# A change to a kernel

A Trainium2 kernel in raw Bass for eight cores. Each change is traced through the code before it is run; then its result is given, and at the end why.

## The inputs

From the reference program:

~~~python
kernel_name = 'mk_seq_postln_d1_jaxref_1024_dd55cb'
def setup_inputs(seed: int = 0):
    np.random.seed(seed)
    _w = jnp.asarray
    def _L0_attn_setup():
        import jax, jax.numpy as jnp
        import numpy as np
        B, S, HID = (2, 2048, 1024)
        NH, NKV, D = (16, 4, 64)
        SCALE = 1.0 / np.sqrt(D).astype(np.float32)
        SOFTCAP = 30.0
        WINDOW = 1024
        NEG = -1e+30
        key = jax.random.key(seed)
        kx, kq, kk, kv, ko = jax.random.split(key, 5)
        std = 0.02
        return {'x': jax.random.normal(kx, (B, S, HID), jnp.float32), 'Wq': jax.random.normal(kq, (NH * D, HID), jnp.float32) * std, 'Wk': jax.random.normal(kk, (NKV * D, HID), jnp.float32) * std, 'Wv': jax.random.normal(kv, (NKV * D, HID), jnp.float32) * std, 'Wo': jax.random.normal(ko, (HID, NH * D), jnp.float32) * std}
    _L0_attn_in = _L0_attn_setup()
    def _L0_ffn_setup():
        import jax, jax.numpy as jnp
        import numpy as np
        EPS = 1e-05
        def _quantize(W):
            gamma = jnp.mean(jnp.abs(W))
            return jnp.clip(jnp.round(W / (gamma + EPS)), -1.0, 1.0)
        key = jax.random.key(seed)
        k_x, k_w1, k_b1, k_w2, k_b2 = jax.random.split(key, 5)
        n_embd = 1024
        d_ff = 4 * n_embd
        B, S = (4, 4096)
        bound1 = 1.0 / np.sqrt(n_embd)
        bound2 = 1.0 / np.sqrt(d_ff)
        x = jax.random.normal(k_x, (B, S, n_embd), dtype=jnp.float32)
        W1 = jax.random.uniform(k_w1, (d_ff, n_embd), jnp.float32, -bound1, bound1)
        b1 = jax.random.uniform(k_b1, (d_ff,), jnp.float32, -bound1, bound1)
        W2 = jax.random.uniform(k_w2, (n_embd, d_ff), jnp.float32, -bound2, bound2)
        b2 = jax.random.uniform(k_b2, (n_embd,), jnp.float32, -bound2, bound2)
        return {'x': x, 'W1': W1, 'b1': b1, 'W2': W2, 'b2': b2}
    _L0_ffn_in = _L0_ffn_setup()
    _d = {
        "L0_attn_x": _L0_attn_in["x"],
        "L0_attn_Wq": _L0_attn_in["Wq"],
        "L0_attn_Wk": _L0_attn_in["Wk"],
        "L0_attn_Wv": _L0_attn_in["Wv"],
        "L0_attn_Wo": _L0_attn_in["Wo"],
        "L0_ffn_W1": _L0_ffn_in["W1"],
        "L0_ffn_b1": _L0_ffn_in["b1"],
        "L0_ffn_W2": _L0_ffn_in["W2"],
        "L0_ffn_b2": _L0_ffn_in["b2"],
    }
    _x0 = _d["L0_attn_x"]
    _d["L0_attn_x"] = jax.random.normal(jax.random.fold_in(jax.random.key(seed), 1), (4, 4096, 1024), dtype=_x0.dtype)
    del _x0
    return _d
~~~

## The kernel

This version passes the check below. Parts that the changes do not touch are left out, as marked.

~~~python
import numpy as np
import ml_dtypes
from contextlib import ExitStack
import concourse.bass as bass
import concourse.mybir as mybir
from concourse.bass_utils import run_bass_kernel_spmd
F32 = mybir.dt.float32
BF16 = mybir.dt.bfloat16
FP8 = mybir.dt.float8e4
I16 = mybir.dt.int16
AF = mybir.ActivationFunctionType
ALU = mybir.AluOpType
AX = mybir.AxisListType
NEG = -1.0e30
ROUND = 12582912.0
B, S, DM = 4, 4096, 1024
NH, NKV, HD = 16, 4, 64
WINDOW = 1024
QTOK = 2048
CTX = 3072
DCH = DM // 128
NCB = CTX // 512
NBLK = QTOK // 512
NREL = 9
CTXCH = CTX // 128
DFF = 4096
NFC = DFF // 128
EPS = 1e-5
QCNT = float(DM * DFF)
NUNIT = 32
NTILE = NUNIT * NREL
NCHUNK = NTILE // 3
NSLOT = 129
NRING = 6
NPASS = 64
def spread(slots, first, per, items):
    for n, item in enumerate(items):
        slots[first + int(n / per)].append(item)
def f1_items(k):
    return [("f1", k, fc) for fc in range(NFC)]
def f2_items(k, lo, hi):
    return [("f2", k, dc * 4 + q) for dc in range(lo, hi) for q in range(4)]
def wo_items(k):
    return [("wo", k, hc) for hc in range(DCH)]
def k_item(cb, p):
    return ("k", cb, p)
def v_items(cb):
    return [("v", cb, 0), ("v", cb, 1)]
def q_items(cb, half):
    return [("q", cb, half * 4 + j) for j in range(4)]
def unit(u):
    blk, rest = divmod(u, 8)
    p, j = divmod(rest, 4)
    return blk, p, blk * 4 + j
PROLOGUE = (q_items(2, 0) + [("k", 0, 0), ("s", 0, 0), ("s", 1, 0)] + v_items(0)
            + [("s", 2, 0), ("s", 3, 0), ("k", 1, 0), ("s", 4, 0)])
SQRT_OF = {("st1", 0): 0, ("st1", 1): 1, ("st2", 0): 2, ("st1", 2): 3, ("st2", 1): 4,
           ("st1", 3): 5, ("st2", 2): 6, ("st2", 3): 7}
def plan():
    fill = [[] for _ in range(NSLOT)]
    spread(fill, 0, 2, [k_item(2, 0)] + v_items(1) + v_items(2))
    spread(fill, 3, 1.67,
           [k_item(0, 1), k_item(1, 1), k_item(2, 1)] + q_items(2, 1)
           + [k_item(3, 0)] + v_items(3) + q_items(3, 0) + [k_item(3, 1)] + q_items(3, 1)
           + [k_item(4, 0)] + v_items(4) + q_items(4, 0) + [k_item(4, 1)]
           + [k_item(5, 0)] + v_items(5) + q_items(5, 0) + [k_item(5, 1)])
    fill[15].append(("gam", 0, 0))
    spread(fill, 24, 2,
           q_items(4, 1)[:2] + wo_items(0) + q_items(4, 1)[2:]
           + [("st1", 0, 0), ("st1", 0, 1)] + q_items(5, 1))
    spread(fill, 34, 2, f1_items(0))
    fill[46].append(("gam", 1, 0))
    first = f2_items(0, 0, 1)
    for dc in range(1, 4):
        first += wo_items(1)[3 * dc - 3:3 * dc] + f2_items(0, dc, dc + 1)
    first += f2_items(0, 4, 5) + [("st1", 1, 0), ("st1", 1, 1)] + f2_items(0, 5, 8)
    spread(fill, 50, 2.2, first)
    spread(fill, 69, 3.3,
           f1_items(1)[:6] + [("st2", 0, 0), ("st2", 0, 1)] + f1_items(1)[6:]
           + f2_items(1, 0, 1) + wo_items(2) + f2_items(1, 1, 4)
           + [("st1", 2, 0), ("st1", 2, 1)] + f2_items(1, 4, 8))
    late = (f1_items(2)[:6] + [("st2", 1, 0), ("st2", 1, 1)] + f1_items(2)[6:]
            + f2_items(2, 0, 1) + wo_items(3) + f2_items(2, 1, 4)
            + [("st1", 3, 0), ("st1", 3, 1)] + f2_items(2, 4, 8)
            + f1_items(3)[:6] + [("st2", 2, 0), ("st2", 2, 1)] + f1_items(3)[6:]
            + f2_items(3, 0, 8) + [("st2", 3, 0), ("st2", 3, 1)])
    spread(fill, 92, 4, late)
    where = {item: c for c in range(NSLOT) for item in fill[c]}
    aux = [[] for _ in range(NSLOT)]
    spread(aux, 2, 2.5, [("gamma", i, 0) for i in range(32)])
    aux[15].append(("thr", 0, 0))
    spread(aux, 16, 2.2, [("quant", i, 0) for i in range(26)])
    spread(aux, 33, 2, [("quant", i, 0) for i in range(26, 32)])
    spread(aux, 19, 1.5, [("gamma", i, 0) for i in range(32, 41)])
    spread(aux, 34, 2, [("gamma", i, 0) for i in range(41, NPASS)])
    aux[46].append(("thr", 1, 0))
    spread(aux, 46, 2.3, [("quant", i, 0) for i in range(32, NPASS)])
    sqrt_at = {}
    for k in range(NBLK):
        spread(aux, where[("wo", k, DCH - 1)], 4, [("cast1", k, dc) for dc in range(DCH)])
        c = where[("st1", k, 1)] + (1 if k < 3 else 0)
        sqrt_at[c] = SQRT_OF[("st1", k)]
        spread(aux, c + 1, 4, [("norm1", k, dc) for dc in range(DCH)])
        c = where[("st2", k, 1)] + (1 if k < 3 else 0)
        sqrt_at[c] = SQRT_OF[("st2", k)]
        aux[c + (1 if k < 3 else 0)].append(("rstd2", k, 0))
    return fill, aux, sqrt_at
FILL, AUX, SQRT_AT = plan()
WHERE = {item: c for c in range(NSLOT) for item in FILL[c]}
AUX_AT = {task: c for c in range(NSLOT) for task in AUX[c]}
def group_table():
    groups, scalar_n, vector_n = {}, 0, 0
    order = [(item, "v") for item in PROLOGUE if item[0] != "s"]
    for c in range(NSLOT):
        for pos, item in enumerate(FILL[c]):
            order.append((item, "s" if item[0] == "f1" and pos in (0, 2) else "v"))
    n = 0
    for item, who in order:
        if item[0] == "f2" and item[2] % 4:
# ... lines 120 to 129 left out
GROUP = group_table()
BY_INDEX = {v[0]: v for v in GROUP.values()}
# ... lines 132 to 134 left out
        for kind, k, j in FILL[c]:
# ... lines 136 to 146 left out
            last[tiles[key]] = GROUP[(kind, k, j)][0]
    return tiles, last
TILES, TILE_LAST = tile_table()
def sync_order():
    at = {GROUP[item][0]: c for item, c in WHERE.items()}
    free = max(WHERE[("k", 5, 1)], WHERE[("q", 5, 3)]) + 1
    loads = []
    for i in range(NPASS):
        loads.append((AUX_AT[("gamma", i - 4, 0)] if i >= 4 else -1, "gamma", i, 0))
    for (kind, k, t), m in TILES.items():
        key = at[TILE_LAST[m - NRING]] if m >= NRING else free
        if k == 0 and kind != "wo":
            key = max(key, AUX_AT[("quant", (0 if kind == "f1" else 32) + 2 * t + 1, 0)])
        loads.append((key, kind, k, t))
    loads.append((8, "x", 0, 0))
    loads.append((AUX_AT[("gamma", NPASS - 1, 0)] + 1, "x", 1, 0))
    loads.append((WHERE[("wo", 2, 0)] - 2, "x", 2, 0))
    loads.append((WHERE[("wo", 3, 0)] - 2, "x", 3, 0))
    return sorted(loads, key=lambda load: load[0])
SEMS = ("consts", "lds", "vrl", "bl", "gwk", "gwv", "gwq0", "gwq1", "xb0", "xb1", "xb2", "xb3", "wos",
        "qin0", "qin1", "qin2", "qin3", "q1red", "gpart", "thr", "vch",
        "qld0", "qld1", "qld2", "qm", "q2cmp", "qout0", "qout1",
        "score", "tanh", "expd", "pv", "normd", "g", "ga", "gd",
        "w0", "w1", "w2", "w3", "w4", "w5", "xl0", "xl1",
        "cast1", "cast2", "var", "sqd", "rs1", "rs2", "x2b", "gch", "ln2o", "ln2v", "ost0", "ost1", "ost3")
def build_nc():
    nc = bass.Bass("TRN2", target_bir_lowering=False)
    xP = nc.dram_tensor("xP", [NCB, 128, DCH * 512], F32, kind="ExternalInput").ap()
    wqP = nc.dram_tensor("wqP", [2, 128, DCH * 512], F32, kind="ExternalInput").ap()
    wkP = nc.dram_tensor("wkP", [128, DCH * 256], F32, kind="ExternalInput").ap()
    wvP = nc.dram_tensor("wvP", [128, DCH * 256], F32, kind="ExternalInput").ap()
    woP = nc.dram_tensor("woP", [DCH, 128, DCH * 128], F32, kind="ExternalInput").ap()
    w1P = nc.dram_tensor("w1P", [32, 128, 1024], F32, kind="ExternalInput").ap()
    w2P = nc.dram_tensor("w2P", [32, 128, 1024], F32, kind="ExternalInput").ap()
    b1c = nc.dram_tensor("b1c", [128, NFC], F32, kind="ExternalInput").ap()
    b2c = nc.dram_tensor("b2c", [128, DCH], F32, kind="ExternalInput").ap()
    trimask = nc.dram_tensor("trimask", [128, 1024], BF16, kind="ExternalInput").ap()
    identin = nc.dram_tensor("identin", [128, 128], BF16, kind="ExternalInput").ap()
    validrep = nc.dram_tensor("validrep", [128, CTXCH * 64], BF16, kind="ExternalInput").ap()
    outP = nc.dram_tensor("outP", [NBLK, 128, DCH * 512], F32, kind="ExternalOutput").ap()
    wob = nc.dram_tensor("wob", [DCH, 128, DCH * 128], BF16).ap()
    w1q = nc.dram_tensor("w1q", [16, 128, 2048], FP8).ap()
    w2q = nc.dram_tensor("w2q", [16, 128, 2048], FP8).ap()
    es = ExitStack()
    with es:
        sem = {name: es.enter_context(nc.semaphore(name)) for name in SEMS}
        sb = lambda name, shape, dt: es.enter_context(nc.sbuf_tensor(name, shape, dt))
        ps = lambda name, shape: es.enter_context(nc.psum_tensor(name, shape, F32))
        tri_sb = sb("tri_sb", [128, 1024], BF16)
        id_sb = sb("id_sb", [128, 128], BF16)
        b1_sb = sb("b1_sb", [128, NFC], F32)
        b2_sb = sb("b2_sb", [128, DCH], F32)
# ... lines 199 to 201 left out
        gpart = sb("gpart", [128, 32], F32)
        gsum = sb("gsum", [128, 2], F32)
        inv = sb("inv", [128, 2], F32)
        cm30 = sb("cm30", [128, 1], F32)
        KT = sb("KT", [128, 2 * CTX], BF16)
        Vv = sb("Vv", [128, CTXCH * 256], BF16)
        vrep = sb("vrep", [128, CTXCH * 64], BF16)
        QT = sb("QT", [128, NBLK * DCH * 512], BF16)
# ... lines 210 to 214 left out
        mean1 = sb("mean1", [128, 512], F32)
        rstd1 = sb("rstd1", [128, 512], F32)
        mean2 = sb("mean2", [128, 512], F32)
        rstd2 = sb("rstd2", [128, 512], F32)
        var_sb = sb("var_sb", [128, 512], F32)
        sig_sb = sb("sig_sb", [128, 512], F32)
        qld = [sb(f"qld{i}", [128, 1024], F32) for i in range(3)]
        qint = [q[:].bitcast(I16).rearrange("p (n two) -> p n two", two=2)[:, :, 0] for q in qld]
        qout = [sb(f"qout{i}", [128, 1024], FP8) for i in range(2)]
        with ExitStack() as early:
            sbe = lambda name, shape, dt: early.enter_context(nc.sbuf_tensor(name, shape, dt))
            qin = [sbe(f"qin{i}", [128, 1024], F32) for i in range(4)]
# ... lines 227 to 241 left out
        x2 = [x2a, x2b_t]
# ... lines 243 to 248 left out
        def g_done(item):
            return GROUP[item][0] + 1
        def weight(tile, fc_or_dc):
            return ring8[TILES[tile] % NRING][:, fc_or_dc * 128:(fc_or_dc + 1) * 128]
        def p_sync(sync):
            def load_tile(kind, k, t):
# ... lines 255 to 263 left out
                else:
                    item = t if kind == "f1" else 16 + t
                    if k == 0:
                        sync.wait_ge(sem["qout0"], 16 * (item + 1))
                        sync.wait_ge(sem["qout1"], 16 * (item + 1))
                    dst, src = ring8[m % NRING][:, :], (w1q if kind == "f1" else w2q)[t]
                sync.dma_start(dst, src).then_inc(sem[f"w{m % NRING}"], 16)
            def x_load(k):
                if k >= 2:
                    sync.wait_ge(sem[f"ost{k % 2}"], 16 * (k // 2))
                if k == 1:
                    sync.wait_ge(sem["q1red"], NPASS)
                sync.dma_start(x2[k % 2][:, :], xP[k + 2]).then_inc(sem[f"xl{k % 2}"], 16)
            def gamma_load(i):
                if i >= 4:
                    sync.wait_ge(sem["q1red"], i - 3)
                src = w1P[i] if i < 32 else w2P[i - 32]
                sync.dma_start(qin[i % 4][:, :], src).then_inc(sem[f"qin{i % 4}"], 16)
            sync.dma_start(id_sb[:, :], identin).then_inc(sem["lds"], 16)
            sync.dma_start(tri_sb[:, :], trimask).then_inc(sem["lds"], 16)
            sync.wait_ge(sem["gwk"], 16)
            sync.dma_start(vrep[:, :], validrep).then_inc(sem["vrl"], 16)
            sync.wait_ge(sem["gwv"], 16)
            sync.dma_start(b1_sb[:, :], b1c).then_inc(sem["bl"], 16)
            sync.dma_start(b2_sb[:, :], b2c).then_inc(sem["bl"], 16)
            sync.wait_ge(sem["xb2"], 16)
            for _, kind, a, b in sync_order():
                if kind == "gamma":
                    gamma_load(a)
                elif kind == "x":
                    x_load(a)
                else:
                    load_tile(kind, a, b)
# ... lines 297 to 303 left out
        def p_gpsimd(gpsimd):
            ch = [0]
            def chain(ins):
                ins.then_inc(sem["gch"], 1)
                ch[0] += 1
                gpsimd.wait_ge(sem["gch"], ch[0])
            def xb_load(cb):
                buf, count = xbuf_of[cb]
                if cb == 4:
                    gpsimd.wait_ge(sem["g"], g_done(("k", 0, 1)))
                elif cb == 5:
                    gpsimd.wait_ge(sem["g"], g_done(("k", 1, 1)))
                gpsimd.dma_start(xb[buf][:, :], xP[cb]).then_inc(sem[f"xb{buf}"], 16)
            gpsimd.dma_start(wq_h[0][:, :], wqP[0]).then_inc(sem["gwq0"], 16)
            xb_load(2)
            gpsimd.dma_start(wk_bf[:, :], wkP).then_inc(sem["gwk"], 16)
            xb_load(0)
            gpsimd.dma_start(wv_bf[:, :], wvP).then_inc(sem["gwv"], 16)
            xb_load(1)
            gpsimd.dma_start(wq_h[1][:, :], wqP[1]).then_inc(sem["gwq1"], 16)
            for cb in (3, 4, 5):
                xb_load(cb)
            for hc in range(DCH):
                gpsimd.dma_start(wob[hc], woP[hc]).then_inc(sem["wos"], 16)
            def quant_load(i):
                src = w1P[i] if i < 32 else w2P[i - 32]
                gpsimd.dma_start(qld[i % 3][:, :], src).then_inc(sem[f"qld{i % 3}"], 16)
            def quant_store(i):
                dst = (w1q if i < 32 else w2q)[(i % 32) // 2][:, (i % 2) * 1024:(i % 2 + 1) * 1024]
                gpsimd.dma_start(dst, qout[i % 2][:, :]).then_inc(sem[f"qout{i % 2}"], 16)
            gpsimd.wait_ge(sem["q1red"], 24)
            for i in range(3):
                quant_load(i)
            for i in range(NPASS):
                w = i // 32
                if i % 32 == 0:
                    gpsimd.wait_ge(sem["thr"], w + 1)
                gpsimd.wait_ge(sem[f"qld{i % 3}"], 16 * (i // 3 + 1))
                gpsimd.tensor_scalar(qld[i % 3][:, :], qld[i % 3][:, :], inv[:, w:w + 1], ROUND,
                                     ALU.mult, ALU.add).then_inc(sem["qm"], 1)
                if i >= 1:
                    gpsimd.wait_ge(sem["q2cmp"], i)
                    quant_store(i - 1)
                    if i + 2 < NPASS:
                        quant_load(i + 2)
            gpsimd.wait_ge(sem["q2cmp"], NPASS)
            quant_store(NPASS - 1)
            def ln2_out(k):
                gpsimd.wait_ge(sem["rs2"], k + 1)
                xk = x2[k % 2]
                for dc in range(DCH if k < 3 else 4):
                    c = slice(dc * 512, (dc + 1) * 512)
                    chain(gpsimd.tensor_tensor(xk[:, c], xk[:, c], mean2[:, :], ALU.subtract))
                    gpsimd.tensor_tensor(xk[:, c], xk[:, c], rstd2[:, :], ALU.mult
                                         ).then_inc(sem["ln2o"], 1)
                    if k == 3:
                        gpsimd.wait_ge(sem["ln2o"], k * DCH + dc + 1)
                        gpsimd.dma_start(outP[k][:, c], xk[:, c]).then_inc(sem["ost1"], 16)
                if k < 3:
                    gpsimd.wait_ge(sem["ln2o"], (k + 1) * DCH)
                    gpsimd.dma_start(outP[k], xk[:, :]).then_inc(sem[f"ost{k % 2}"], 16)
            for k in range(NBLK):
                ln2_out(k)
        def p_tensor(tensor):
            def bank(item):
                n = GROUP[item][0]
                if n >= 2:
                    _, who, count = BY_INDEX[n - 2]
                    tensor.wait_ge(sem["ga" if who == "s" else "gd"], count)
                return gps[n % 2]
# ... lines 374 to 380 left out
            def tile_in(tile):
                m = TILES[tile]
                tensor.wait_ge(sem[f"w{m % NRING}"], 16 * (m // NRING + 1))
# ... lines 384 to 394 left out
                tensor.wait_ge(sem["gwv"], 16)
# ... lines 396 to 415 left out
                tile_in(("wo", k, hc))
# ... lines 417 to 430 left out
                s = sem["cast1" if kind == "st1" else "cast2"]
# ... lines 432 to 439 left out
            def ffn1(k, fc):
                tile = ("f1", k, fc // 2)
                tile_in(tile)
                if fc == 0:
                    tensor.wait_ge(sem["x2b"], DCH * (k + 1))
                out = bank(("f1", k, fc))
                for dc in range(DCH):
                    mm = tensor.matmul(out[:, :], weight(tile, (fc % 2) * 8 + dc), QT_r[:, k, dc, :],
                                       start=(dc == 0), stop=(dc == DCH - 1))
                mm.then_inc(sem["g"], 1)
            def ffn2(k, j):
# ... lines 451 to 508 left out
            def pv(c):
# ... lines 510 to 514 left out
                P = Pst[c % 2]
# ... lines 516 to 557 left out
        def p_scalar(scalar):
            def relu(it):
                _, k, fc = it
                n = GROUP[it][0]
                scalar.wait_ge(sem["g"], n + 1)
                scalar.activation(hT[:, fc * 512:(fc + 1) * 512], gps[n % 2][:, :], AF.Relu,
                                  bias=b1_sb[:, fc:fc + 1], scale=1.0).then_inc(sem["ga"], 1)
            def sigma(n):
                scalar.wait_ge(sem["var"], n + 1)
                if n >= 1:
                    scalar.wait_ge(sem["rs1"], sum(1 for key, m in SQRT_OF.items() if m < n and key[0] == "st1"))
                    scalar.wait_ge(sem["rs2"], sum(1 for key, m in SQRT_OF.items() if m < n and key[0] == "st2"))
                scalar.activation(sig_sb[:, :], var_sb[:, :], AF.Sqrt).then_inc(sem["sqd"], 1)
            def tanh(T):
                scalar.wait_ge(sem["score"], T + 1)
                if T % 3 == 0 and T >= 3:
                    scalar.wait_ge(sem["expd"], T // 3)
                scalar.activation(Tst[:, (T % 3) * 1024:(T % 3 + 1) * 1024], spsP[T % 2][:, :],
                                  AF.Tanh, scale=1.0 / 240.0).then_inc(sem["tanh"], 1)
            scalar.wait_ge(sem["consts"], 1)
            scalar.wait_ge(sem["bl"], 16 * 2)
            for c in range(NSLOT):
                if c < NCHUNK:
                    for T in range(3 * c, 3 * c + 3):
                        tanh(T)
                if c >= 1 and len(FILL[c - 1]) > 2 and FILL[c - 1][2][0] == "f1":
                    relu(FILL[c - 1][2])
                if c < NCHUNK:
                    scalar.wait_ge(sem["tanh"], 3 * c + 3)
                    if c >= 2:
                        scalar.wait_ge(sem["pv"], c - 1)
                    scalar.activation(Pst[c % 2][:, :], Tst[:, :], AF.Exp, bias=cm30[:, :],
                                      scale=30.0).then_inc(sem["expd"], 1)
                if FILL[c] and FILL[c][0][0] == "f1":
                    relu(FILL[c][0])
                if c in SQRT_AT:
                    sigma(SQRT_AT[c])
        def p_vector(vector):
            ch = [0]
            def chain(ins):
                ins.then_inc(sem["vch"], 1)
                ch[0] += 1
                vector.wait_ge(sem["vch"], ch[0])
# ... lines 601 to 612 left out
            def gamma_reduce(i):
                vector.wait_ge(sem[f"qin{i % 4}"], 16 * (i // 4 + 1))
                vector.tensor_reduce(
                    qred[:, (i % 32) * 8:(i % 32) * 8 + 8], qin[i % 4][:].rearrange("p (a x) -> p a x", a=8),
                    AX.X, ALU.add, apply_absolute_value=True).then_inc(sem["q1red"], 1)
            def gamma_parts(w):
                vector.wait_ge(sem["q1red"], 32 * (w + 1))
                vector.tensor_reduce(
                    gpart[:, w * 16:(w + 1) * 16],
                    qred[:, :].rearrange("p (a x) -> p a x", a=16),
                    AX.X, ALU.add).then_inc(sem["gpart"], 1)
            def thresholds(w):
                chain(vector.tensor_scalar(gsum[:, w:w + 1], gsum[:, w:w + 1], 1.0 / QCNT, EPS,
                                           ALU.mult, ALU.add))
                vector.reciprocal(inv[:, w:w + 1], gsum[:, w:w + 1]).then_inc(sem["thr"], 1)
            def quantize(i):
                vector.wait_ge(sem["qm"], i + 1)
                if i >= 2:
                    vector.wait_ge(sem[f"qout{i % 2}"], 16 * (i // 2))
                vector.tensor_scalar(qout[i % 2][:, :], qint[i % 3], 1.0, -1.0, ALU.min, ALU.max,
                                     saturate=False).then_inc(sem["q2cmp"], 1)
            def cast1(k, dc):
                xk = x2[k % 2]
                c = slice(dc * 512, (dc + 1) * 512)
                if dc == 0:
                    vector.wait_ge(sem["gd"], GROUP[("wo", k, DCH - 1)][2])
                chain(vector.tensor_copy(QT_r[:, k, dc, :], xk[:, c]))
                vector.tensor_tensor(sq1[:, c], QT_r[:, k, dc, :], QT_r[:, k, dc, :], ALU.mult
                                     ).then_inc(sem["cast1"], 1)
            def cast2(k, dc):
                xk = x2[k % 2]
                c = slice(dc * 512, (dc + 1) * 512)
                vector.wait_ge(sem["gd"], GROUP[("f2", k, dc * 4)][2])
                chain(vector.tensor_copy(QT_r[:, k, dc, :], xk[:, c]))
                vector.tensor_tensor(sq2[:, c], QT_r[:, k, dc, :], QT_r[:, k, dc, :], ALU.mult
                                     ).then_inc(sem["cast2"], 1)
            def norm1(k, dc):
                xk = x2[k % 2]
                c = slice(dc * 512, (dc + 1) * 512)
                if dc == 0:
                    vector.wait_ge(sem["sqd"], SQRT_OF[("st1", k)] + 1)
                    vector.reciprocal(rstd1[:, :], sig_sb[:, :]).then_inc(sem["rs1"], 1)
                chain(vector.tensor_tensor(xk[:, c], xk[:, c], mean1[:, :], ALU.subtract))
                if dc == 0:
                    vector.wait_ge(sem["rs1"], k + 1)
                chain(vector.tensor_tensor(xk[:, c], xk[:, c], rstd1[:, :], ALU.mult))
                vector.tensor_copy(QT_r[:, k, dc, :], xk[:, c]).then_inc(sem["x2b"], 1)
            def rstd_2(k):
                vector.wait_ge(sem["sqd"], SQRT_OF[("st2", k)] + 1)
                vector.reciprocal(rstd2[:, :], sig_sb[:, :]).then_inc(sem["rs2"], 1)
                if k < 3:
                    return
                vector.wait_ge(sem["rs2"], k + 1)
# ... lines 666 to 671 left out
            def evacuate(it):
                kind, k, j = it
                n = GROUP[it][0]
                src = gps[n % 2]
                if kind == "f2" and j % 4 != 3:
                    return
                vector.wait_ge(sem["g"], n + 1)
                if kind == "k":
                    vector.tensor_copy(KT[:, j * CTX + k * 512: j * CTX + k * 512 + 512], src[:, :]
                                       ).then_inc(sem["gd"], 1)
                elif kind == "v":
                    vector.tensor_copy(Vv[:, (k * 4 + 2 * j) * 256: (k * 4 + 2 * j) * 256 + 512],
                                       src[:, :]).then_inc(sem["gd"], 1)
                elif kind == "q":
                    vector.tensor_copy(QT_r[:, k - 2, j, :], src[:, :]).then_inc(sem["gd"], 1)
                elif kind == "wo":
                    if j == 0:
                        vector.wait_ge(sem[f"xl{k % 2}"], 16 * (k // 2 + 1))
                    xs = x2[k % 2][:, j * 512:(j + 1) * 512]
                    vector.tensor_tensor(xs, src[:, :], xs, ALU.add).then_inc(sem["gd"], 1)
                elif kind == "gam":
                    vector.tensor_reduce(
                        gsum[:, k:k + 1], src[:, 0:16], AX.X, ALU.add).then_inc(sem["gd"], 1)
                    vector.wait_ge(sem["gd"], GROUP[it][2])
                elif kind == "f1":
                    vector.tensor_scalar(hT[:, j * 512:(j + 1) * 512], src[:, :],
                                         b1_sb[:, j:j + 1], 0.0, ALU.add, ALU.max
                                         ).then_inc(sem["gd"], 1)
                elif kind == "f2":
                    dc = j // 4
                    xs = x2[k % 2][:, dc * 512:(dc + 1) * 512]
                    vector.scalar_tensor_tensor(xs, src[:, :], b2_sb[:, dc:dc + 1], xs,
                                                ALU.add, ALU.add).then_inc(sem["gd"], 1)
                    cast2(k, dc)
                else:
                    mean = mean1 if kind == "st1" else mean2
                    if j == 0:
                        if kind == "st2" and k >= 1:
                            vector.wait_ge(sem["ln2o"], DCH * k)
                        vector.tensor_single_scalar(mean[:, :], src[:, :], 1.0 / DM, ALU.mult
                                                    ).then_inc(sem["gd"], 1)
                        vector.wait_ge(sem["gd"], GROUP[it][2])
                    else:
                        m = SQRT_OF[(kind, k)]
                        if m >= 1:
                            vector.wait_ge(sem["sqd"], m)
                        chain(vector.tensor_tensor(var_sb[:, :], mean[:, :], mean[:, :], ALU.mult))
                        vector.scalar_tensor_tensor(var_sb[:, :], src[:, :], 1.0 / DM, var_sb[:, :],
                                                    ALU.mult, ALU.subtract).then_inc(sem["gd"], 1)
                        vector.wait_ge(sem["gd"], GROUP[it][2])
                        vector.tensor_scalar(var_sb[:, :], var_sb[:, :], 0.0, EPS, ALU.max, ALU.add
                                             ).then_inc(sem["var"], 1)
            def side_work(task):
                kind, k, j = task
                if kind == "gamma":
                    gamma_reduce(k)
                elif kind == "thr":
                    thresholds(k)
                elif kind == "quant":
                    quantize(k)
                elif kind == "cast1":
                    cast1(k, j)
                elif kind == "norm1":
                    norm1(k, j)
                else:
                    rstd_2(k)
# ... lines 738 to 740 left out
            for it in PROLOGUE:
                if it[0] != "s":
                    evacuate(it)
            vector.wait_ge(sem["bl"], 16 * 2)
            for c in range(NSLOT):
                for w in range(2):
                    if ("gam", w, 0) in FILL[c]:
                        gamma_parts(w)
                tasks = list(AUX[c])
                evac = [it for it in FILL[c][:2] if GROUP[it][1] == "v"]
                if c % 3 and tasks and evac and tasks[0][0] in ("gamma", "quant"):
                    side_work(tasks.pop(0))
                for n, it in enumerate(evac):
                    evacuate(it)
                    if n == 0 and len(evac) == 2 and tasks and tasks[0][0] in ("gamma", "quant"):
                        side_work(tasks.pop(0))
                if c % 3 == 2 and c < NCHUNK:
                    normalize(c // 3)
                for it in FILL[c][2:]:
                    if GROUP[it][1] == "v":
                        evacuate(it)
                for task in tasks:
                    side_work(task)
        with nc.Block() as blk:
            blk.sync(p_sync)
# ... lines 766 to 770 left out
_NC = None
def _get_nc():
    global _NC
    if _NC is None:
        _NC = build_nc()
    return _NC
def _rows(a, lead):
    return a.reshape(lead, 128, -1).transpose(1, 0, 2)
def _host_inputs(inputs):
# ... lines 780 to 783 left out
    wo = np.asarray(inputs["L0_attn_Wo"], dtype=np.float32)
# ... lines 785 to 798 left out
    w1P = np.ascontiguousarray(
        w1.T.reshape(DCH, 128, NFC, 128).transpose(2, 1, 0, 3).reshape(32, 128, 1024))
    w2P = np.ascontiguousarray(
        w2.T.reshape(4, 8, 128, DCH, 128).transpose(3, 0, 2, 1, 4).reshape(32, 128, 1024))
    b1c = np.ascontiguousarray(b1.reshape(NFC, 128).T)
    b2c = np.ascontiguousarray(b2.reshape(DCH, 128).T)
# ... lines 805 to 808 left out
    trim = np.ascontiguousarray(
        np.concatenate([np.tile(m0, (1, 4)), np.tile(m8, (1, 4))],
# ... lines 811 to 818 left out
        xc = np.zeros((CTX, DM), dtype=np.float32)
# ... lines 820 to 845 left out
~~~

## The check

Each version is built for the chip and then run in the instruction-level simulator with its race detector on. The run must end, and the outputs must be finite and agree with the reference within bounds. A version can fail by a data race, a semaphore race, a deadlock, NaN or inf, wrong values, a read of memory that it has not written, or a refusal by the build. The simulator fills memory that was never written with NaN and refuses most reads of bytes that still belong to an earlier tile.

## Change 1, to the kernel above

~~~diff
--- before.py
+++ after.py
@@ -7,7 +7,6 @@
 F32 = mybir.dt.float32
 BF16 = mybir.dt.bfloat16
 FP8 = mybir.dt.float8e4
-I16 = mybir.dt.int16
 AF = mybir.ActivationFunctionType
 ALU = mybir.AluOpType
 AX = mybir.AxisListType
@@ -56,20 +55,21 @@
             + [("s", 2, 0), ("s", 3, 0), ("k", 1, 0), ("s", 4, 0)])
 SQRT_OF = {("st1", 0): 0, ("st1", 1): 1, ("st2", 0): 2, ("st1", 2): 3, ("st2", 1): 4,
            ("st1", 3): 5, ("st2", 2): 6, ("st2", 3): 7}
+COST = {"gamma": 1.25, "cast1": 0.95, "rstd1": 3.4, "norm1": 1.25}
+ROOM = (3.0, 3.4, 1.3)
 def plan():
     fill = [[] for _ in range(NSLOT)]
     spread(fill, 0, 2, [k_item(2, 0)] + v_items(1) + v_items(2))
-    spread(fill, 3, 1.67,
+    spread(fill, 3, 1.63,
            [k_item(0, 1), k_item(1, 1), k_item(2, 1)] + q_items(2, 1)
-           + [k_item(3, 0)] + v_items(3) + q_items(3, 0) + [k_item(3, 1)] + q_items(3, 1)
+           + [k_item(3, 0)] + v_items(3) + q_items(3, 0) + [k_item(3, 1)]
            + [k_item(4, 0)] + v_items(4) + q_items(4, 0) + [k_item(4, 1)]
-           + [k_item(5, 0)] + v_items(5) + q_items(5, 0) + [k_item(5, 1)])
+           + [k_item(5, 0)] + v_items(5) + q_items(5, 0) + [k_item(5, 1)] + q_items(3, 1))
     fill[15].append(("gam", 0, 0))
-    spread(fill, 24, 2,
-           q_items(4, 1)[:2] + wo_items(0) + q_items(4, 1)[2:]
-           + [("st1", 0, 0), ("st1", 0, 1)] + q_items(5, 1))
+    spread(fill, 25, 2, wo_items(0) + q_items(4, 1)[:2] + [("st1", 0, 0), ("st1", 0, 1)]
+           + q_items(4, 1)[2:] + q_items(5, 1))
     spread(fill, 34, 2, f1_items(0))
-    fill[46].append(("gam", 1, 0))
+    fill[43].append(("gam", 1, 0))
     first = f2_items(0, 0, 1)
     for dc in range(1, 4):
         first += wo_items(1)[3 * dc - 3:3 * dc] + f2_items(0, dc, dc + 1)
@@ -87,23 +87,31 @@
     spread(fill, 92, 4, late)
     where = {item: c for c in range(NSLOT) for item in fill[c]}
     aux = [[] for _ in range(NSLOT)]
-    spread(aux, 2, 2.5, [("gamma", i, 0) for i in range(32)])
-    aux[15].append(("thr", 0, 0))
-    spread(aux, 16, 2.2, [("quant", i, 0) for i in range(26)])
-    spread(aux, 33, 2, [("quant", i, 0) for i in range(26, 32)])
-    spread(aux, 19, 1.5, [("gamma", i, 0) for i in range(32, 41)])
-    spread(aux, 34, 2, [("gamma", i, 0) for i in range(41, NPASS)])
-    aux[46].append(("thr", 1, 0))
-    spread(aux, 46, 2.3, [("quant", i, 0) for i in range(32, NPASS)])
+    used = [0.0] * NSLOT
+    def pack(first, tasks, share=1.0, over=0.0):
+        c = first
+        for task in tasks:
+            while used[c] + COST[task[0]] > share * ROOM[c % 3] + over and c < NSLOT - 1:
+                c += 1
+            aux[c].append(task)
+            used[c] += COST[task[0]]
     sqrt_at = {}
     for k in range(NBLK):
-        spread(aux, where[("wo", k, DCH - 1)], 4, [("cast1", k, dc) for dc in range(DCH)])
-        c = where[("st1", k, 1)] + (1 if k < 3 else 0)
+        c = where[("wo", k, DCH - 1)]
+        pack(c, [("cast1", k, dc) for dc in range(DCH)], 1.0, 5.0)
+        c = where[("st1", k, 1)] + 1
         sqrt_at[c] = SQRT_OF[("st1", k)]
-        spread(aux, c + 1, 4, [("norm1", k, dc) for dc in range(DCH)])
+        pack(c, [("rstd1", k, 0)], 1.0, 3.5)
+        pack(c + 1, [("norm1", k, dc) for dc in range(DCH)], 1.0, 2.0)
         c = where[("st2", k, 1)] + (1 if k < 3 else 0)
         sqrt_at[c] = SQRT_OF[("st2", k)]
         aux[c + (1 if k < 3 else 0)].append(("rstd2", k, 0))
+    pack(2, [("gamma", i, 0) for i in range(32)])
+    aux[15].append(("thr", 0, 0))
+    for n, i in enumerate(range(32, 46)):
+        aux[18 + n].append(("gamma", i, 0))
+    pack(33, [("gamma", i, 0) for i in range(46, NPASS)])
+    aux[43].append(("thr", 1, 0))
     return fill, aux, sqrt_at
 FILL, AUX, SQRT_AT = plan()
 WHERE = {item: c for c in range(NSLOT) for item in FILL[c]}
@@ -113,7 +121,8 @@
     order = [(item, "v") for item in PROLOGUE if item[0] != "s"]
     for c in range(NSLOT):
         for pos, item in enumerate(FILL[c]):
-            order.append((item, "s" if item[0] == "f1" and pos in (0, 2) else "v"))
+            few = len(FILL[c]) < 3
+            order.append((item, "s" if item[0] == "f1" and pos in (0, 2) and not few else "v"))
     n = 0
     for item, who in order:
         if item[0] == "f2" and item[2] % 4:
@@ -147,16 +156,18 @@
             last[tiles[key]] = GROUP[(kind, k, j)][0]
     return tiles, last
 TILES, TILE_LAST = tile_table()
+QUANT_AT = ([15 + n * 2 // 3 for n in range(32)] + [43 + n * 2 // 3 for n in range(32)])
 def sync_order():
     at = {GROUP[item][0]: c for item, c in WHERE.items()}
     free = max(WHERE[("k", 5, 1)], WHERE[("q", 5, 3)]) + 1
     loads = []
     for i in range(NPASS):
         loads.append((AUX_AT[("gamma", i - 4, 0)] if i >= 4 else -1, "gamma", i, 0))
+        loads.append((QUANT_AT[max(i - 3, 0)], "quant", i, 0))
     for (kind, k, t), m in TILES.items():
         key = at[TILE_LAST[m - NRING]] if m >= NRING else free
         if k == 0 and kind != "wo":
-            key = max(key, AUX_AT[("quant", (0 if kind == "f1" else 32) + 2 * t + 1, 0)])
+            key = max(key, QUANT_AT[(0 if kind == "f1" else 32) + 2 * t + 1] + 1)
         loads.append((key, kind, k, t))
     loads.append((8, "x", 0, 0))
     loads.append((AUX_AT[("gamma", NPASS - 1, 0)] + 1, "x", 1, 0))
@@ -165,7 +176,7 @@
     return sorted(loads, key=lambda load: load[0])
 SEMS = ("consts", "lds", "vrl", "bl", "gwk", "gwv", "gwq0", "gwq1", "xb0", "xb1", "xb2", "xb3", "wos",
         "qin0", "qin1", "qin2", "qin3", "q1red", "gpart", "thr", "vch",
-        "qld0", "qld1", "qld2", "qm", "q2cmp", "qout0", "qout1",
+        "qld0", "qld1", "qld2", "q2cmp", "qout0", "qout1", "qout2", "xc",
         "score", "tanh", "expd", "pv", "normd", "g", "ga", "gd",
         "w0", "w1", "w2", "w3", "w4", "w5", "xl0", "xl1",
         "cast1", "cast2", "var", "sqd", "rs1", "rs2", "x2b", "gch", "ln2o", "ln2v", "ost0", "ost1", "ost3")
@@ -202,6 +213,8 @@
         gpart = sb("gpart", [128, 32], F32)
         gsum = sb("gsum", [128, 2], F32)
         inv = sb("inv", [128, 2], F32)
+        lim = sb("lim", [128, 2], F32)
+        nlim = sb("nlim", [128, 2], F32)
         cm30 = sb("cm30", [128, 1], F32)
         KT = sb("KT", [128, 2 * CTX], BF16)
         Vv = sb("Vv", [128, CTXCH * 256], BF16)
@@ -217,10 +230,9 @@
         mean2 = sb("mean2", [128, 512], F32)
         rstd2 = sb("rstd2", [128, 512], F32)
         var_sb = sb("var_sb", [128, 512], F32)
-        sig_sb = sb("sig_sb", [128, 512], F32)
+        sig_sb = var_sb
         qld = [sb(f"qld{i}", [128, 1024], F32) for i in range(3)]
-        qint = [q[:].bitcast(I16).rearrange("p (n two) -> p n two", two=2)[:, :, 0] for q in qld]
-        qout = [sb(f"qout{i}", [128, 1024], FP8) for i in range(2)]
+        qout = [sb(f"qout{i}", [128, 1024], FP8) for i in range(3)]
         with ExitStack() as early:
             sbe = lambda name, shape, dt: early.enter_context(nc.sbuf_tensor(name, shape, dt))
             qin = [sbe(f"qin{i}", [128, 1024], F32) for i in range(4)]
@@ -264,8 +276,8 @@
                 else:
                     item = t if kind == "f1" else 16 + t
                     if k == 0:
-                        sync.wait_ge(sem["qout0"], 16 * (item + 1))
-                        sync.wait_ge(sem["qout1"], 16 * (item + 1))
+                        for n in (2 * item, 2 * item + 1):
+                            sync.wait_ge(sem[f"qout{n % 3}"], 16 * (n // 3 + 1))
                     dst, src = ring8[m % NRING][:, :], (w1q if kind == "f1" else w2q)[t]
                 sync.dma_start(dst, src).then_inc(sem[f"w{m % NRING}"], 16)
             def x_load(k):
@@ -279,17 +291,25 @@
                     sync.wait_ge(sem["q1red"], i - 3)
                 src = w1P[i] if i < 32 else w2P[i - 32]
                 sync.dma_start(qin[i % 4][:, :], src).then_inc(sem[f"qin{i % 4}"], 16)
+            def quant_load(i):
+                if i == 0:
+                    sync.wait_ge(sem["q1red"], 28)
+                if i >= 3:
+                    sync.wait_ge(sem["q2cmp"], i - 2)
+                src = w1P[i] if i < 32 else w2P[i - 32]
+                sync.dma_start(qld[i % 3][:, :], src).then_inc(sem[f"qld{i % 3}"], 16)
             sync.dma_start(id_sb[:, :], identin).then_inc(sem["lds"], 16)
             sync.dma_start(tri_sb[:, :], trimask).then_inc(sem["lds"], 16)
+            sync.dma_start(b1_sb[:, :], b1c).then_inc(sem["bl"], 16)
+            sync.dma_start(b2_sb[:, :], b2c).then_inc(sem["bl"], 16)
             sync.wait_ge(sem["gwk"], 16)
             sync.dma_start(vrep[:, :], validrep).then_inc(sem["vrl"], 16)
-            sync.wait_ge(sem["gwv"], 16)
-            sync.dma_start(b1_sb[:, :], b1c).then_inc(sem["bl"], 16)
-            sync.dma_start(b2_sb[:, :], b2c).then_inc(sem["bl"], 16)
             sync.wait_ge(sem["xb2"], 16)
             for _, kind, a, b in sync_order():
                 if kind == "gamma":
                     gamma_load(a)
+                elif kind == "quant":
+                    quant_load(a)
                 elif kind == "x":
                     x_load(a)
                 else:
@@ -311,8 +331,10 @@
                 buf, count = xbuf_of[cb]
                 if cb == 4:
                     gpsimd.wait_ge(sem["g"], g_done(("k", 0, 1)))
+                    gpsimd.wait_ge(sem["q1red"], 6)
                 elif cb == 5:
                     gpsimd.wait_ge(sem["g"], g_done(("k", 1, 1)))
+                    gpsimd.wait_ge(sem["q1red"], 14)
                 gpsimd.dma_start(xb[buf][:, :], xP[cb]).then_inc(sem[f"xb{buf}"], 16)
             gpsimd.dma_start(wq_h[0][:, :], wqP[0]).then_inc(sem["gwq0"], 16)
             xb_load(2)
@@ -324,30 +346,30 @@
             for cb in (3, 4, 5):
                 xb_load(cb)
             for hc in range(DCH):
+                gpsimd.wait_ge(sem["q1red"], 20 + hc)
                 gpsimd.dma_start(wob[hc], woP[hc]).then_inc(sem["wos"], 16)
-            def quant_load(i):
-                src = w1P[i] if i < 32 else w2P[i - 32]
-                gpsimd.dma_start(qld[i % 3][:, :], src).then_inc(sem[f"qld{i % 3}"], 16)
-            def quant_store(i):
-                dst = (w1q if i < 32 else w2q)[(i % 32) // 2][:, (i % 2) * 1024:(i % 2 + 1) * 1024]
-                gpsimd.dma_start(dst, qout[i % 2][:, :]).then_inc(sem[f"qout{i % 2}"], 16)
-            gpsimd.wait_ge(sem["q1red"], 24)
-            for i in range(3):
-                quant_load(i)
-            for i in range(NPASS):
+            def quantize(i):
                 w = i // 32
                 if i % 32 == 0:
                     gpsimd.wait_ge(sem["thr"], w + 1)
                 gpsimd.wait_ge(sem[f"qld{i % 3}"], 16 * (i // 3 + 1))
-                gpsimd.tensor_scalar(qld[i % 3][:, :], qld[i % 3][:, :], inv[:, w:w + 1], ROUND,
-                                     ALU.mult, ALU.add).then_inc(sem["qm"], 1)
-                if i >= 1:
-                    gpsimd.wait_ge(sem["q2cmp"], i)
-                    quant_store(i - 1)
-                    if i + 2 < NPASS:
-                        quant_load(i + 2)
-            gpsimd.wait_ge(sem["q2cmp"], NPASS)
-            quant_store(NPASS - 1)
+                q = qld[i % 3][:, :]
+                chain(gpsimd.tensor_scalar(q, q, lim[:, w:w + 1], nlim[:, w:w + 1], ALU.min, ALU.max))
+                chain(gpsimd.tensor_scalar(q, q, inv[:, w:w + 1], ROUND, ALU.mult, ALU.add))
+                if i >= 3:
+                    gpsimd.wait_ge(sem[f"qout{i % 3}"], 16 * (i // 3))
+                gpsimd.tensor_scalar(qout[i % 3][:, :], q, -ROUND, 1.0, ALU.add, ALU.mult,
+                                     saturate=False).then_inc(sem["q2cmp"], 1)
+                gpsimd.wait_ge(sem["q2cmp"], i + 1)
+                dst = (w1q if i < 32 else w2q)[(i % 32) // 2][:, (i % 2) * 1024:(i % 2 + 1) * 1024]
+                gpsimd.dma_start(dst, qout[i % 3][:, :]).then_inc(sem[f"qout{i % 3}"], 16)
+            def ln1_center(k):
+                gpsimd.wait_ge(sem["gd"], GROUP[("st1", k, 0)][2])
+                xk = x2[k % 2]
+                for dc in range(DCH):
+                    c = slice(dc * 512, (dc + 1) * 512)
+                    gpsimd.tensor_tensor(xk[:, c], xk[:, c], mean1[:, :], ALU.subtract
+                                         ).then_inc(sem["xc"], 1)
             def ln2_out(k):
                 gpsimd.wait_ge(sem["rs2"], k + 1)
                 xk = x2[k % 2]
@@ -362,8 +384,17 @@
                 if k < 3:
                     gpsimd.wait_ge(sem["ln2o"], (k + 1) * DCH)
                     gpsimd.dma_start(outP[k], xk[:, :]).then_inc(sem[f"ost{k % 2}"], 16)
-            for k in range(NBLK):
-                ln2_out(k)
+            for i in range(NPASS):
+                quantize(i)
+                if i == 23:
+                    ln1_center(0)
+            ln1_center(1)
+            ln2_out(0)
+            ln1_center(2)
+            ln2_out(1)
+            ln1_center(3)
+            ln2_out(2)
+            ln2_out(3)
         def p_tensor(tensor):
             def bank(item):
                 n = GROUP[item][0]
@@ -440,10 +471,10 @@
             def ffn1(k, fc):
                 tile = ("f1", k, fc // 2)
                 tile_in(tile)
-                if fc == 0:
-                    tensor.wait_ge(sem["x2b"], DCH * (k + 1))
                 out = bank(("f1", k, fc))
                 for dc in range(DCH):
+                    if fc == 0:
+                        tensor.wait_ge(sem["x2b"], DCH * k + dc + 1)
                     mm = tensor.matmul(out[:, :], weight(tile, (fc % 2) * 8 + dc), QT_r[:, k, dc, :],
                                        start=(dc == 0), stop=(dc == DCH - 1))
                 mm.then_inc(sem["g"], 1)
@@ -559,14 +590,12 @@
             def relu(it):
                 _, k, fc = it
                 n = GROUP[it][0]
+                scalar.wait_ge(sem["bl"], 16 * 2)
                 scalar.wait_ge(sem["g"], n + 1)
                 scalar.activation(hT[:, fc * 512:(fc + 1) * 512], gps[n % 2][:, :], AF.Relu,
                                   bias=b1_sb[:, fc:fc + 1], scale=1.0).then_inc(sem["ga"], 1)
             def sigma(n):
                 scalar.wait_ge(sem["var"], n + 1)
-                if n >= 1:
-                    scalar.wait_ge(sem["rs1"], sum(1 for key, m in SQRT_OF.items() if m < n and key[0] == "st1"))
-                    scalar.wait_ge(sem["rs2"], sum(1 for key, m in SQRT_OF.items() if m < n and key[0] == "st2"))
                 scalar.activation(sig_sb[:, :], var_sb[:, :], AF.Sqrt).then_inc(sem["sqd"], 1)
             def tanh(T):
                 scalar.wait_ge(sem["score"], T + 1)
@@ -575,7 +604,6 @@
                 scalar.activation(Tst[:, (T % 3) * 1024:(T % 3 + 1) * 1024], spsP[T % 2][:, :],
                                   AF.Tanh, scale=1.0 / 240.0).then_inc(sem["tanh"], 1)
             scalar.wait_ge(sem["consts"], 1)
-            scalar.wait_ge(sem["bl"], 16 * 2)
             for c in range(NSLOT):
                 if c < NCHUNK:
                     for T in range(3 * c, 3 * c + 3):
@@ -622,15 +650,10 @@
                     qred[:, :].rearrange("p (a x) -> p a x", a=16),
                     AX.X, ALU.add).then_inc(sem["gpart"], 1)
             def thresholds(w):
-                chain(vector.tensor_scalar(gsum[:, w:w + 1], gsum[:, w:w + 1], 1.0 / QCNT, EPS,
+                chain(vector.tensor_scalar(lim[:, w:w + 1], gsum[:, w:w + 1], 1.0 / QCNT, EPS,
                                            ALU.mult, ALU.add))
-                vector.reciprocal(inv[:, w:w + 1], gsum[:, w:w + 1]).then_inc(sem["thr"], 1)
-            def quantize(i):
-                vector.wait_ge(sem["qm"], i + 1)
-                if i >= 2:
-                    vector.wait_ge(sem[f"qout{i % 2}"], 16 * (i // 2))
-                vector.tensor_scalar(qout[i % 2][:, :], qint[i % 3], 1.0, -1.0, ALU.min, ALU.max,
-                                     saturate=False).then_inc(sem["q2cmp"], 1)
+                vector.tensor_single_scalar(nlim[:, w:w + 1], lim[:, w:w + 1], -1.0, ALU.mult)
+                vector.reciprocal(inv[:, w:w + 1], lim[:, w:w + 1]).then_inc(sem["thr"], 1)
             def cast1(k, dc):
                 xk = x2[k % 2]
                 c = slice(dc * 512, (dc + 1) * 512)
@@ -646,15 +669,15 @@
                 chain(vector.tensor_copy(QT_r[:, k, dc, :], xk[:, c]))
                 vector.tensor_tensor(sq2[:, c], QT_r[:, k, dc, :], QT_r[:, k, dc, :], ALU.mult
                                      ).then_inc(sem["cast2"], 1)
+            def rstd_1(k):
+                vector.wait_ge(sem["sqd"], SQRT_OF[("st1", k)] + 1)
+                vector.reciprocal(rstd1[:, :], sig_sb[:, :]).then_inc(sem["rs1"], 1)
             def norm1(k, dc):
                 xk = x2[k % 2]
                 c = slice(dc * 512, (dc + 1) * 512)
                 if dc == 0:
-                    vector.wait_ge(sem["sqd"], SQRT_OF[("st1", k)] + 1)
-                    vector.reciprocal(rstd1[:, :], sig_sb[:, :]).then_inc(sem["rs1"], 1)
-                chain(vector.tensor_tensor(xk[:, c], xk[:, c], mean1[:, :], ALU.subtract))
-                if dc == 0:
                     vector.wait_ge(sem["rs1"], k + 1)
+                vector.wait_ge(sem["xc"], DCH * k + dc + 1)
                 chain(vector.tensor_tensor(xk[:, c], xk[:, c], rstd1[:, :], ALU.mult))
                 vector.tensor_copy(QT_r[:, k, dc, :], xk[:, c]).then_inc(sem["x2b"], 1)
             def rstd_2(k):
@@ -694,6 +717,7 @@
                         gsum[:, k:k + 1], src[:, 0:16], AX.X, ALU.add).then_inc(sem["gd"], 1)
                     vector.wait_ge(sem["gd"], GROUP[it][2])
                 elif kind == "f1":
+                    vector.wait_ge(sem["bl"], 16 * 2)
                     vector.tensor_scalar(hT[:, j * 512:(j + 1) * 512], src[:, :],
                                          b1_sb[:, j:j + 1], 0.0, ALU.add, ALU.max
                                          ).then_inc(sem["gd"], 1)
@@ -714,7 +738,10 @@
                     else:
                         m = SQRT_OF[(kind, k)]
                         if m >= 1:
-                            vector.wait_ge(sem["sqd"], m)
+                            vector.wait_ge(sem["rs1"], sum(1 for key, o in SQRT_OF.items()
+                                                           if o < m and key[0] == "st1"))
+                            vector.wait_ge(sem["rs2"], sum(1 for key, o in SQRT_OF.items()
+                                                           if o < m and key[0] == "st2"))
                         chain(vector.tensor_tensor(var_sb[:, :], mean[:, :], mean[:, :], ALU.mult))
                         vector.scalar_tensor_tensor(var_sb[:, :], src[:, :], 1.0 / DM, var_sb[:, :],
                                                     ALU.mult, ALU.subtract).then_inc(sem["gd"], 1)
@@ -727,8 +754,8 @@
                     gamma_reduce(k)
                 elif kind == "thr":
                     thresholds(k)
-                elif kind == "quant":
-                    quantize(k)
+                elif kind == "rstd1":
+                    rstd_1(k)
                 elif kind == "cast1":
                     cast1(k, j)
                 elif kind == "norm1":
@@ -741,25 +768,22 @@
             for it in PROLOGUE:
                 if it[0] != "s":
                     evacuate(it)
-            vector.wait_ge(sem["bl"], 16 * 2)
             for c in range(NSLOT):
                 for w in range(2):
                     if ("gam", w, 0) in FILL[c]:
                         gamma_parts(w)
-                tasks = list(AUX[c])
-                evac = [it for it in FILL[c][:2] if GROUP[it][1] == "v"]
-                if c % 3 and tasks and evac and tasks[0][0] in ("gamma", "quant"):
-                    side_work(tasks.pop(0))
-                for n, it in enumerate(evac):
-                    evacuate(it)
-                    if n == 0 and len(evac) == 2 and tasks and tasks[0][0] in ("gamma", "quant"):
-                        side_work(tasks.pop(0))
+                for it in FILL[c][:2]:
+                    if GROUP[it][1] == "v":
+                        evacuate(it)
+                first = 1 if c % 3 == 2 and AUX[c] and AUX[c][0][0] == "gamma" else 0
+                for task in AUX[c][:first]:
+                    side_work(task)
                 if c % 3 == 2 and c < NCHUNK:
                     normalize(c // 3)
                 for it in FILL[c][2:]:
                     if GROUP[it][1] == "v":
                         evacuate(it)
-                for task in tasks:
+                for task in AUX[c][first:]:
                     side_work(task)
         with nc.Block() as blk:
             blk.sync(p_sync)
~~~

### Trace

1. The diff, hunk by hunk.
   - `I16` goes. `COST` and `ROOM` arrive.
   - `plan()`: q(3,1) moves after k(5,1), the wo(0) group starts at slot 25, and the second `gam`/`thr` go to slot 43. `aux` is filled by `pack`, and "quant" tasks leave it.
   - `group_table`: an f1 in a slot with fewer than three items is marked "v".
   - `QUANT_AT` and `sync_order`: quant loads go on the sync queue, with new keys.
   - Semaphores: "qm" goes; "qout2" and "xc" come.
   - SBUF: `lim` and `nlim` come, `sig_sb` becomes `var_sb`, and `qout` has three buffers.
   - `load_tile` waits per qout residue; `quant_load` is on sync; the `bl` loads come earlier.
   - GPSIMD: waits on `q1red`, all of `quantize`, `ln1_center` (x2, mean1, xc), and a new order of work.
   - `ffn1` waits on x2b per dc.
   - ScalarE: the `bl` wait moves into `relu`, and the rs1 and rs2 waits in `sigma` go.
   - VectorE: `thresholds`, `rstd_1`, `norm1`, the st1/st2 variance waits, and a reordered slot loop.

2. `pack` by hand. `while used[c] + COST[task[0]] > share * ROOM[c % 3] + over`. For gamma, share is 1.0, over is 0 and the cost is 1.25.
   - c % 3 == 0, room 3.0: 1.25 and 2.5 fit, 3.75 does not, so two.
   - c % 3 == 1, room 3.4: two again, as 3.75 > 3.4.
   - c % 3 == 2, room 1.3: one.
   
   That is five per three slots. The earlier packs (cast1, rstd1, norm1) start at slot 28 or later, so `used` is zero in the first slots.

3. Gamma tasks 0 to 31 start at slot 2. Slot 2 takes i=0, slot 3 takes 1 and 2, slot 4 takes 3 and 4, slot 5 takes 5. Slots 6 to 8 bring the total to 11, slots 9 to 11 to 16, slots 12 to 14 to 21. Slots 15 to 17 bring it to 26, slots 18 to 20 to 31, and i=31 lands in slot 21. The old `spread(aux, 2, 2.5, ...)` put i=31 at 2 + int(12.4) = slot 14.

4. Question: who needs all 32, and when? `fill[15].append(("gam", 0, 0))` is unchanged. VectorE at c=15 first runs `if ("gam", w, 0) in FILL[c]: gamma_parts(w)`, which begins `vector.wait_ge(sem["q1red"], 32 * (w + 1))`, that is 32. The printed increment of q1red is in `gamma_reduce`, called only by VectorE's own `side_work`. Before the top of slot 15 the queue has issued 21 reduces (i=0 to 20). Reduces 21 to 31 stand behind the wait in the same instruction stream, so q1red stops at 21 and the wait is never met.

5. Does anything let VectorE run later slots first? The loop is a Python loop that emits one in-order stream; the Trainium skill's PSUM page calls the VectorE queue strict FIFO. No branch moves `gamma_parts` after the tasks, and its q1red wait cannot be met by another engine. The loads of qin for the first 21 reduces wait only for q1red i-3, so VectorE does arrive at this point.

6. Could an earlier stop or race come before slot 15? GPSIMD's xb_load(4) waits q1red 6, reached in slot 5, and k(4,0) is item 15 of its list, slot 3 + int(15/1.63) = 12. xb_load(5) waits q1red 14, reached in slot 10 (11 by slot 8, 13 in slot 9, 15 in slot 10), and k(5,0) is item 23, slot 17. Both are fed in time.

7. The moved q(3,1) items are numbers 31 to 34, slots 22 and 23. The units of blk 1 with p=1 start at u=12, chunk 36, so Q is ready in time. `free` is 22, keyed on k(5,1) and q(5,3); the guard inside `load_tile` is partly left out and no verdict is taken from it.

8. The second block, same pattern: norm1(0). st1(0,1) is item 11 of its list, slot 25+5=30; rstd1 goes to 31 and norm1 packs from 32 with over=2.0. Slot 32 has 3.3, so two; slot 33 has 5.0, so four (5.0 > 5.0 is false); slot 34 gets dc 6 and 7. FILL[34] is f1(0,0) and f1(0,1). VectorE evacuates FILL[34][:2] before the tasks, while PE's f1(0,0) at dc=6 waits `DCH * k + dc + 1` = 7 on x2b. Only six are done. This is a second cycle, reached later than slot 15.

9. f1 with `few`: FILL[34] has two items, so `who` is "v" and VectorE evacuates f1(0,0). ScalarE still runs `if FILL[c] and FILL[c][0][0] == "f1": relu(FILL[c][0])` without a test on `who`. Both engines would read one `gps` bank and write one piece of hT. That would be a data race, but it needs slot 34, which VectorE never gets to.

10. `thresholds` writes `lim` under `chain`, then `nlim`, then `inv` with the thr increment. `nlim` has no increment of its own, and GPSIMD reads it after thr. VectorE's queue is in order, and thr is on the later instruction. It is met only after the `gam` evacuation, so it lies behind the stop of step 4 in any case.

11. The arithmetic of `quantize`: clamping to ±lim, multiplying by inv, adding and subtracting ROUND gives -1, 0 or 1. Two pointer scalars are both F32, SBUF operands are legal on GPSIMD, and each step is chained. The stores use residues mod 3 and `load_tile` waits 16*(n//3+1) on the same residue. Nothing fails here.

12. `sig_sb = var_sb`: Sqrt works in place, and the next writer waits on rs1 and rs2 for earlier m, so the reciprocal has read it. ln1_center waits for st1(k,0), whose matmuls waited for cast1, so cast1 has read x2. SBUF changes are plus 1 KiB and 16 bytes, less 2 KiB, so space is no issue.

13. Weighing: step 4 is a self-wait on VectorE, certain on every schedule and met first, at slot 15. The second cycle (step 8) and the race of step 9 come at slot 34 and are out of reach. With VectorE stopped, PE's next `bank` waits on gd, ScalarE runs out of scores, and GPSIMD waits on thr or q1red for ever. The forecast is a deadlock.

Verdict before the run: it deadlocks (chance of passing: 2 in 100).

### Result

The version deadlocked.

~~~text
DeadlockException: Deadlock detected!
simulate(): machine quiescent with 5 timeline(s) still parked — deadlock:
  Core 0: DVE waits for an instruction of its own.
  Core 0: DVE is stuck at I-7730 (EventSemaphore, just before kernel.py:648): q1red (Sem117) is 21 and must be >= 32. DVE I-7740 (TensorReduce, kernel.py:643) would add 1, but comes 10 instructions after this wait, on the same engine; 42 more instructions would add to it.
  Core 0: PL is stuck at I-733 (EventSemaphore, just before kernel.py:350): q1red (Sem117) is 21 and must be >= 22. DVE I-7740 (TensorReduce, kernel.py:643) would add 1, but comes 10 instructions after I-7730, where DVE is stuck; 42 more instructions would add to it.
  Core 0: PE is stuck at I-2326 (EventSemaphore, just before kernel.py:459): gpart (Sem118) is 0 and must be >= 1. DVE I-7731 (TensorReduce, kernel.py:648) would add 1, but comes 1 instruction after I-7730, where DVE is stuck; 1 more instruction would add to it.
  Core 0: SP is stuck at I-100 (EventSemaphore, just before kernel.py:300): q1red (Sem117) is 21 and must be >= 28. DVE I-7740 (TensorReduce, kernel.py:643) would add 1, but comes 10 instructions after I-7730, where DVE is stuck; 42 more instructions would add to it.
  Core 0: ACT is stuck at I-9023 (EventSemaphore, just before kernel.py:604): score (Sem129) is 51 and must be >= 52. PE I-2331 (Matmult, kernel.py:529) would add 1, but comes 5 instructions after I-2326, where PE is stuck; 236 more instructions would add to it.
~~~

## Trying a fix

Steps 3 and 4 found this stop: DVE waits at line 648 for q1red 32 with 21, and its own I-7740 stands behind. PL, SP, PE and ACT follow. Gammas 0 to 31 must precede slot 15; the same packing leaves only 59 before slot 43. Steps 8 and 9 name two further repairs, included here.

~~~diff
--- before.py
+++ after.py
@@ -103,13 +103,13 @@
         sqrt_at[c] = SQRT_OF[("st1", k)]
         pack(c, [("rstd1", k, 0)], 1.0, 3.5)
-        pack(c + 1, [("norm1", k, dc) for dc in range(DCH)], 1.0, 2.0)
+        pack(c + 1, [("norm1", k, dc) for dc in range(DCH)], 1.0, 4.0)
         c = where[("st2", k, 1)] + (1 if k < 3 else 0)
         sqrt_at[c] = SQRT_OF[("st2", k)]
         aux[c + (1 if k < 3 else 0)].append(("rstd2", k, 0))
-    pack(2, [("gamma", i, 0) for i in range(32)])
+    spread(aux, 2, 2.5, [("gamma", i, 0) for i in range(32)])
     aux[15].append(("thr", 0, 0))
     for n, i in enumerate(range(32, 46)):
         aux[18 + n].append(("gamma", i, 0))
-    pack(33, [("gamma", i, 0) for i in range(46, NPASS)])
+    spread(aux, 33, 2, [("gamma", i, 0) for i in range(46, NPASS)])
     aux[43].append(("thr", 1, 0))
     return fill, aux, sqrt_at
@@ -617,5 +617,5 @@
                     scalar.activation(Pst[c % 2][:, :], Tst[:, :], AF.Exp, bias=cm30[:, :],
                                       scale=30.0).then_inc(sem["expd"], 1)
-                if FILL[c] and FILL[c][0][0] == "f1":
+                if FILL[c] and FILL[c][0][0] == "f1" and GROUP[FILL[c][0]][1] == "s":
                     relu(FILL[c][0])
                 if c in SQRT_AT:
~~~

Gamma 31 lands in slot 14 and gamma 63 in slot 41, before the waits at 15 and 43. norm1(0) fills slots 32 and 33 with four tasks each, ahead of f1(0,0) at 34, and ScalarE skips groups marked "v". Sync keys follow the new slots, and their loads stay ahead of use. The remaining risk lies in left-out lines: the ring guard beside the later q(3,1) reads, and the waits in ffn2. A pass is more likely than not. Chance of passing: 71 in 100.

The patched version passed the check.

The run confirms that the four edits together pass; the patched version was not run on a chip. The fault is cured by moving the reduces ahead of their waits, with none of VectorE's waits added or dropped. Given up is the budgeted packing of gamma 0 to 31 and 46 to 63, which leaves `COST["gamma"]` unused. No run tested the norm1 edit or the ScalarE edit alone. No further printed place needs mending.

## Why change 1 failed

The rule that decides the case is that a wait whose count needs increments that stand behind it in the same in-order stream is never met. It comes from the code, since only `gamma_reduce` raises q1red, and from the strict FIFO of VectorE in the Trainium skill's PSUM page. Before the change, `spread(aux, 2, 2.5, ...)` put reduce 31 in slot 14, ahead of that wait.

On a chip. The version would hang too, since nothing else increments q1red.

The SP wait hides another cycle, which no run showed alone. `quant_load(0)` waits for 28 but sorts ahead of gamma loads 25 and later, which would cap q1red at 25. The same spread cures it: the load of gamma 31 then has key 12, ahead of the quant key 15.

The trace in hindsight. The forecast was right. Step 4 decided it; steps 2 and 3 recount correctly to 21 before slot 15.

Step 13 is false in "PE's next `bank` waits on gd": PE is stuck on gpart. Its ScalarE and GPSIMD predictions match the message.

Steps 8 and 9 (neither run alone) agree with the code. In the patched version `over` is 4.0, which finishes norm1(0) in slot 33, and ScalarE's relu for position 0 tests `GROUP`; the relu for position 2 needs more than two items, so `few` never touches it.

The trace missed the SP cycle and the repeat at slot 43; the try found only the repeat, by count.

Step 12's cast1 wait rests on left-out lines. The passing run keeps the lines of steps 10 to 12 as the change wrote them and meets no fault there under the check.

To carry over. When tasks are re-packed under a budget in an in-order engine's slot plan, count how many land before each wait on that engine's own increments, and compare with the waited value, for every repeat of the wait.
